# A change to a kernel

A Trainium2 kernel in raw Bass for eight cores. Each change is traced through the code before it is run; then its result is given, and at the end why.

## The inputs

From the reference program:

~~~python
kernel_name = 'mk_prb_d1_jaxref_1024_aeea22'
def setup_inputs(seed: int = 0):
    np.random.seed(seed)
    _w = jnp.asarray
    def _L0_attn_setup():
        import jax, jax.numpy as jnp
        import numpy as np
        NUM_HEADS = 16
        ENCODER_DIM = 1024
        HEAD_DIM = ENCODER_DIM // NUM_HEADS
        BATCH, SEQ_LEN = (2, 2048)
        def alibi_slopes(num_heads):
            x = (2.0 ** 8) ** (1.0 / num_heads)
            return jnp.asarray([1.0 / x ** (i + 1) for i in range(num_heads)], dtype=jnp.float32)
        key = jax.random.key(seed)
        ks = jax.random.split(key, 9)
        d = ENCODER_DIM
        s = 0.02
        return {'inputs': jax.random.normal(ks[0], (BATCH, SEQ_LEN, d), dtype=jnp.float32), 'Wq': jax.random.normal(ks[1], (d, d), dtype=jnp.float32) * s, 'bq': jax.random.normal(ks[2], (d,), dtype=jnp.float32) * s, 'Wk': jax.random.normal(ks[3], (d, d), dtype=jnp.float32) * s, 'bk': jax.random.normal(ks[4], (d,), dtype=jnp.float32) * s, 'Wv': jax.random.normal(ks[5], (d, d), dtype=jnp.float32) * s, 'bv': jax.random.normal(ks[6], (d,), dtype=jnp.float32) * s, 'Wo': jax.random.normal(ks[7], (d, d), dtype=jnp.float32) * s, 'bo': jax.random.normal(ks[8], (d,), dtype=jnp.float32) * s}
    _L0_attn_in = _L0_attn_setup()
    def _L0_ffn_setup():
        import jax, jax.numpy as jnp
        import numpy as np
        D_IN, D_HID = (1024, 4096)
        def _ternary(key, shape):
            return jax.random.randint(key, shape, -1, 2).astype(jnp.float32)
        def _tlin(x, w, s):
            return jnp.einsum('bsi,oi->bso', x, w) * s
        key = jax.random.key(seed)
        ks = jax.random.split(key, 12)
        inv = lambda fan: 1.0 / np.sqrt(fan).astype(np.float32)
        return {'x': jax.random.normal(ks[0], (4, 2048, D_IN), dtype=jnp.float32), 'w1_w': _ternary(ks[1], (D_HID, D_IN)), 'w1_s': jax.random.uniform(ks[2], (D_HID,), dtype=jnp.float32) * inv(D_IN), 'w2_w': _ternary(ks[3], (D_HID, D_IN)), 'w2_s': jax.random.uniform(ks[4], (D_HID,), dtype=jnp.float32) * inv(D_IN), 'h1_w': _ternary(ks[5], (D_HID, D_HID)), 'h1_s': jax.random.uniform(ks[6], (D_HID,), dtype=jnp.float32) * inv(D_HID), 'h2_w': _ternary(ks[7], (D_HID, D_HID)), 'h2_s': jax.random.uniform(ks[8], (D_HID,), dtype=jnp.float32) * inv(D_HID), 'w3_w': _ternary(ks[9], (D_IN, D_HID)), 'w3_s': jax.random.uniform(ks[10], (D_IN,), dtype=jnp.float32) * inv(D_HID)}
    _L0_ffn_in = _L0_ffn_setup()
    _d = {
        "L0_attn_inputs": _L0_attn_in["inputs"],
        "L0_attn_Wq": _L0_attn_in["Wq"],
        "L0_attn_bq": _L0_attn_in["bq"],
        "L0_attn_Wk": _L0_attn_in["Wk"],
        "L0_attn_bk": _L0_attn_in["bk"],
        "L0_attn_Wv": _L0_attn_in["Wv"],
        "L0_attn_bv": _L0_attn_in["bv"],
        "L0_attn_Wo": _L0_attn_in["Wo"],
        "L0_attn_bo": _L0_attn_in["bo"],
        "L0_ffn_w1_w": _L0_ffn_in["w1_w"],
        "L0_ffn_w1_s": _L0_ffn_in["w1_s"],
        "L0_ffn_w2_w": _L0_ffn_in["w2_w"],
        "L0_ffn_w2_s": _L0_ffn_in["w2_s"],
        "L0_ffn_h1_w": _L0_ffn_in["h1_w"],
        "L0_ffn_h1_s": _L0_ffn_in["h1_s"],
        "L0_ffn_h2_w": _L0_ffn_in["h2_w"],
        "L0_ffn_h2_s": _L0_ffn_in["h2_s"],
        "L0_ffn_w3_w": _L0_ffn_in["w3_w"],
        "L0_ffn_w3_s": _L0_ffn_in["w3_s"],
    }
    _x0 = _d["L0_attn_inputs"]
    _d["L0_attn_inputs"] = jax.random.normal(jax.random.fold_in(jax.random.key(seed), 1), (4, 4096, 1024), dtype=_x0.dtype)
    del _x0
    return _d
~~~

## The kernel

This version passes the check below. Parts that the changes do not touch are left out, as marked.

~~~python
import math
from contextlib import ExitStack
import numpy as np
import concourse.bass as bass
import concourse.mybir as mybir
from concourse.bass_utils import run_bass_kernel_spmd
F32 = mybir.dt.float32
BF16 = mybir.dt.bfloat16
AF = mybir.ActivationFunctionType
ALU = mybir.AluOpType
B, S, E, H, D = 4, 4096, 1024, 16, 64
DH, QC, NKT = 4096, 2048, 32
THRESH = 64.0
EPS = 1e-5
_xb = (2.0 ** 8) ** (1.0 / H)
SLOPES32 = [float(np.float32(1.0 / _xb ** (i + 1))) for i in range(H)]
def _kt0(h):
    lo = 3968.0 - THRESH / SLOPES32[h]
    return 0 if lo <= 0 else min(NKT - 1, int(math.ceil(lo / 128.0)))
KT0 = [_kt0(h) for h in range(H)]
NP = H // 2
PK0 = [min(KT0[2 * P], KT0[2 * P + 1]) for P in range(NP)]
P0 = [min(P for P in range(NP) if PK0[P] <= kt) for kt in range(NKT)]
KOFF = [sum(NKT - PK0[p] for p in range(P)) * 128 for P in range(NP)]
NPT = sum(NKT - k for k in PK0)
VOFF = [sum(NP - P0[k] for k in range(kt)) * 130 for kt in range(NKT)]
PAIR_ORDER = [7, 0, 6, 1, 5, 2, 4, 3]
BASE = 16512
XN_AT, XIN_AT, V_AT, K_AT, Q_AT, TAB_AT = 0, 65536, 81888, 116224, 150016, 182784
DYN_AT = TAB_AT + 3840
TOK = [(0, 342), (1024, 1366), (684, 1708)]
HN = [342, 342, 340]
A_SZ = 16 * 342 * 2
RAW_AT, T_AT, G_AT, X_AT = 76608, 92992, 125824, 169600
SLOT_OF = [i % 7 if i < 14 else (i - 14) % 3 for i in range(NKT)]
SLOT_NEXT = [next((j for j in range(i + 1, NKT) if SLOT_OF[j] == SLOT_OF[i]), None) for i in range(NKT)]
SLOT_USE = [sum(SLOT_OF[j] == SLOT_OF[i] for j in range(i + 1)) for i in range(NKT)]
def v_units(kt, hf):
    pa = max(P0[kt], 4 * hf)
    return [("V", kt, pa, 4 * hf + 4)] if pa < 4 * hf + 4 else []
def k_units(c, hf):
    return [("K", P, c, 0) for P in range(4 * hf + 3, 4 * hf - 1, -1) if PK0[P] < 4 * c + 4]
def tile_units(kt):
    u = v_units(kt, 1) + v_units(kt, 0)
    return u + k_units(kt // 4, 1) + k_units(kt // 4, 0) if kt % 4 == 0 else u
AFTER = [[] for _ in range(NKT)]
# ... lines 47 to 50 left out
for _i in range(6, NKT):
    AFTER[_i] = tile_units(33 - _i)
AFTER[31] = AFTER[31] + tile_units(1) + tile_units(0)
UNITS = [u for a in AFTER for u in a]
UNIT0 = [sum(len(a) for a in AFTER[:i]) for i in range(NKT)]
NU = len(UNITS)
V_DONE = {kt: max(n for n, u in enumerate(UNITS) if u[0] == "V" and u[1] == kt) + 1 for kt in range(NKT)}
BATCHES = [[(qc, P, k) for k in range(kt, min(kt + 2, NKT))]
           for qc in range(4) for P in PAIR_ORDER for kt in range(PK0[P], NKT, 2)]
NB = len(BATCHES)
def sides(P, kt):
    return [s for s in (0, 1) if kt >= KT0[2 * P + s]]
N0 = {}
_n = 0
for _b in BATCHES:
    for _ev in _b:
        N0[_ev] = _n
        _n += len(sides(_ev[1], _ev[2]))
NS = _n
GROUP = {(qc, P): qc * NP + k for qc in range(4) for k, P in enumerate(PAIR_ORDER)}
G_END = {GROUP[qc, P]: N0[qc, P, NKT - 1] + len(sides(P, NKT - 1)) for qc in range(4) for P in range(NP)}
G_OF = {GROUP[k]: k for k in GROUP}
G_BATCH = {GROUP[qc, P]: b + 1 for b, evs in enumerate(BATCHES) for qc, P, kt in evs if kt == NKT - 1}
G_DONE = {b: g for g, b in G_BATCH.items()}
M_OF, M_TR = {}, {}
_m = 0
for _b in range(NB + 2):
    for _ev in BATCHES[_b] if _b < NB else ():
        for _k in range(len(sides(_ev[1], _ev[2]))):
            M_OF[N0[_ev] + _k] = _m
            _m += 1
    if _b - 1 in G_DONE:
        M_TR[G_DONE[_b - 1]] = _m
        _m += 1
NM = _m
def filler_order():
    fill, ffn = [], [(k, u) for u in range(128) for k in ("w1", "w2")]
    urgent, todo = [], 0
    for b in range(NB):
        if b - 4 in G_DONE and G_DONE[b - 4] % NP == NP - 1:
            urgent += [("wo", G_DONE[b - 4] // NP * 8 + fo) for fo in range(8)]
        if urgent:
            fill.append(urgent.pop(0))
        else:
            fill.append(ffn[todo])
            todo += 1
    return fill + ffn[todo:] + [("wo", 24 + fo) for fo in range(8)]
FILL = filler_order()
NF = len(FILL)
FIDX = {t: f for f, t in enumerate(FILL)}
F_BANKS = [[6, 7][f % 2] if f < NB else [6, 7, 0, 1, 2, 5][(f - NB) % 6] for f in range(NF)]
F_LAST = {bk: max(f for f in range(NF) if F_BANKS[f] == bk) for bk in (0, 1, 2, 5, 6, 7)}
F_PREV = [max([g for g in range(f) if F_BANKS[g] == F_BANKS[f]], default=None) for f in range(NF)]
def store_pieces(tc):
    got = []
    for p in range(3):
        for t in range(2):
            a, b = max(tc * 512, TOK[p][t]), min(tc * 512 + 512, TOK[p][t] + HN[p])
            if a < b:
                got.append((p, t, a, b))
    return got
def u_of(u):
    return u // 2, 2 * (u // 64) + u % 2
HO_CNT = [sum(len(store_pieces(u_of(v)[1])) for v in range(u % 3, u + 1, 3)) for u in range(128)]
HO_END = [[HO_CNT[max(v for v in range(64 * T + 64) if v % 3 == k)] for k in range(3)] for T in range(2)]
def ac_of(w):
    return w % 2 if w < 24 else w - 24
AC_CNT = [sum(ac_of(v) == ac_of(w) for v in range(w + 1)) for w in range(32)]
LAYERS = [(p, y, j) for p in range(3) for y, m in ((0, 16), (1, 16), (2, 4)) for j in range(m)]
NJ = len(LAYERS)
JOF = {k: J for J, k in enumerate(LAYERS)}
HCNT = [sum(LAYERS[i][1] < 2 for i in range(J)) for J in range(NJ)]
OPS = ["h11", "h21", "h22", "t1", "t2", "t3", "t4"]
PRODUCTS = ["h11", "h21", "t4", "t2", "t3", "t1", "h22"]
C11, U2, U3, C21, U4, C22, C12 = range(7)
FREES = [None, C11, C21, U2, U3, C22, C12]
RESULTS = [("c11", C11, 0, 0), ("c21", C21, 1, 0), ("c22", C22, 1, 1), ("c12", C12, 0, 1)]
def build_nc():
    nc = bass.Bass("TRN2", target_bir_lowering=False)
    es = ExitStack()
    xk = nc.dram_tensor("xk", [NKT, 128, E], F32, kind="ExternalInput").ap()
    xT = nc.dram_tensor("xT", [8, 128, QC], F32, kind="ExternalInput").ap()
    WD = {n: nc.dram_tensor(n, [E, E], F32, kind="ExternalInput").ap() for n in ("Wq", "Wk", "Wv", "Wo")}
    cvec = nc.dram_tensor("cvec", [128, 200], F32, kind="ExternalInput").ap()
    w12 = nc.dram_tensor("w12", [32, 128, 2, 8, 128], F32, kind="ExternalInput").ap()
    h1sl = nc.dram_tensor("h1sl", [32, 128, 32, 128], F32, kind="ExternalInput").ap()
    h2sl = nc.dram_tensor("h2sl", [32, 128, 32, 128], F32, kind="ExternalInput").ap()
    w3sl = nc.dram_tensor("w3sl", [8, 128, 32, 128], F32, kind="ExternalInput").ap()
    out = nc.dram_tensor("out", [8, 128, QC], F32, kind="ExternalOutput").ap()
    h_d = nc.dram_tensor("h_d", [3, 2, 128, 32, 342], BF16, kind="Internal").ap()
    w3_d = nc.dram_tensor("w3_d", [8, 128, 32, 128], BF16, kind="Internal").ap()
    nc.alloc_sbuf_tensor("arena", [128, 106368], BF16)
    def sb(name, shape, dt, at):
        return nc.alloc_sbuf_tensor_at(name, shape, dt, offset=BASE + at).ap()
    XN = sb("XN", [128, 2, 2, 8, 1024], BF16, XN_AT)
    V = sb("V", [128, NPT * 130], BF16, V_AT)
    K = sb("K", [128, NPT * 128], BF16, K_AT)
    Q = sb("Q", [128, 4, 8, 512], BF16, Q_AT)
    Wk = sb("Wk", [128, 8, 1024], BF16, Q_AT)
    Wv = sb("Wv", [128, 8, 1024], BF16, Q_AT + 16384)
    cv = sb("cv", [128, 200], F32, TAB_AT)
    p2 = sb("p2", [128, 512], F32, TAB_AT + 800)
    ws = sb("ws", [128, 64], F32, TAB_AT + 2848)
    idb = sb("idb", [128, 128], BF16, TAB_AT + 3104)
    st = sb("st", [128, 4, 16], F32, TAB_AT + 3360)
    eps = sb("eps", [128, 1], F32, TAB_AT + 3616)
    xin = [sb(f"xin{i}", [128, 1024], F32, DYN_AT + 4096 * i if i < 3 else XIN_AT + 2048 + 4096 * (i - 3))
           for i in range(7)]
    xnb = [sb(f"xnb{i}", [128, 1024], BF16, DYN_AT + 12288 + 2048 * i if i < 2 else XIN_AT) for i in range(3)]
    idf = sb("idf", [128, 128], F32, DYN_AT + 24576)
    XV = [sb(f"XV{i}", [128, 8, 128], BF16, DYN_AT + 16384 + 2048 * i) for i in range(4)]
    Wq = sb("Wq", [128, 8, 1024], BF16, 49152)
    eT = [sb(f"eT{i}", [128, 512], BF16, DYN_AT + 1024 * i if i < 6 else 47104 + 1024 * (i - 6)) for i in range(8)]
    C = [sb(f"C{i}", [128, 4, 2, 64], BF16, DYN_AT + 6144 + 1024 * i) for i in range(2)]
    RC = sb("RC", [128, 2, 2, 4], F32, DYN_AT + 8192)
    TH = [sb(f"TH{i}", [128, 512], F32, DYN_AT + 14336 + 2048 * i) for i in range(2)]
    HO = [sb(f"HO{i}", [128, 512], BF16, DYN_AT + 18432 + 1024 * i) for i in range(3)]
    AC = [sb(f"AC{i}", [128, 512], F32, DYN_AT + 21504 + 2048 * i if i < 2 else 32768 + 2048 * (i - 2))
          for i in range(8)]
    W12 = [sb(f"W12{i}", [128, 2, 8, 128], BF16, 32768 + 4096 * i) for i in range(3)]
    Wo = sb("Wo", [128, 8, 1024], BF16, 49152)
    SETS = [{k: sb("B" + k, [128, 16, 342], BF16, at) for k, at in (
        ("t2", T_AT), ("t4", T_AT + A_SZ), ("t3", T_AT + 2 * A_SZ), ("h11", G_AT), ("h21", G_AT + A_SZ),
        ("h22", G_AT + 2 * A_SZ), ("t1", G_AT + 3 * A_SZ))},
        {k: sb("A" + k, [128, 16, 342], BF16, A_SZ * i) for i, k in enumerate(OPS)}]
    QW = {k: [sb(f"W{k}{i}", [128, 16, 128], BF16, at) for i, at in enumerate(two)] for k, two in (
        ("11", (RAW_AT, DYN_AT + 9632)), ("12", (RAW_AT + 4096, DYN_AT + 13728)),
# ... lines 178 to 180 left out
    R = {k: sb("R" + k, [128, 342], F32, DYN_AT + 1376 * i)
         for i, k in enumerate(("p1", "u2", "u3", "c11", "c12", "c21", "c22"))}
    TF = [sb(f"TF{i}", [128, 342], F32, TAB_AT + 800 + 1376 * i) for i in range(2)]
    PS2 = [nc.alloc_psum_tensor(f"PS{i}", [128, 1024], F32).ap() for i in range(4)]
    BK = [PS2[i // 2][:, (i % 2) * 512:(i % 2 + 1) * 512] for i in range(8)]
    def sem(n):
        return es.enter_context(nc.semaphore(n))
# ... lines 188 to 193 left out
    l_ho = [sem(f"l_ho{i}") for i in range(3)]
    l_ac = [sem(f"l_ac{i}") for i in range(8)]
    l_g = [sem(f"l_g{i}") for i in range(8)]
    l_cp = sem("l_cp")
    l_w3 = [sem(f"l_w3{i}") for i in range(8)]
    l_q = {k: [sem(f"l_q{k}{i}") for i in range(2)] for k in QW}
    l_o = [sem(f"l_o{i}") for i in range(4)]
    s_idf, s_sel, s_idb = sem("s_idf"), sem("s_sel"), sem("s_idb")
    s_bn, s_ag, s_sd, s_rc, s_ap = sem("s_bn"), sem("s_ag"), sem("s_sd"), sem("s_rc"), sem("s_ap")
    s_tr, s_ev, s_xv, s_u, s_ue = sem("s_tr"), sem("s_ev"), sem("s_xv"), sem("s_u"), sem("s_ue")
    s_tab, s_ones = sem("s_tab"), sem("s_ones")
    s_q, s_qa, s_qd = sem("s_q"), sem("s_qa"), sem("s_qd")
    s_qk, s_exp, s_av, s_ca, s_cb = sem("s_qk"), sem("s_exp"), sem("s_av"), sem("s_ca"), sem("s_cb")
    s_rd, s_tp = sem("s_rd"), sem("s_tp")
    s_f, s_th, s_tm, s_fd = sem("s_f"), sem("s_th"), sem("s_tm"), sem("s_fd")
    s_gs, s_pr, s_sm, s_p1, s_cm = sem("s_gs"), sem("s_pr"), sem("s_sm"), sem("s_p1"), sem("s_cm")
    s_ac, s_df, s_ct = sem("s_ac"), sem("s_df"), sem("s_ct")
    ones = V.rearrange("p (t s c) -> p t s c", s=2, c=65)[:, :, :, 64:65]
    RING = [0, 1, 2, 5]
    def side_bank(s):
        return BK[3 + s][:, 0:260].rearrange("p (b c) -> p b c", c=65)
    def own(d, qc):
        return XN[:, 0, qc // 2, d, (qc % 2) * 512:(qc % 2 + 1) * 512]
    def xn_at(kt):
        c0 = (kt % 16) * 64
        return XN[:, :, kt // 16, :, c0:c0 + 64]
    def unit_bank(n):
        return 3 + n % 5
    def q_evict_count(m, par):
        return sum(PAIR_ORDER[v % 8] % 2 == par for v in range(m + 1))
    Q_LAST = {unit_bank(NU + m): m for m in range(27, 32)}
    def operands(p, y):
        return SETS[(p + y) % 2]
    def arrived(e, k, J):
        e.wait_ge(l_q[k][J % 2], 16 * (J // 2 + 1))
    def tensor_program(e):
        e.wait_ge(s_idb, 1)
        for i in range(NKT):
# ... lines 232 to 235 left out
            for d in range(8):
                t = e.transpose(pt[:, d * 128:(d + 1) * 128], xnb[i % 3][:, d * 128:(d + 1) * 128], idb[:, :])
            t.then_inc(s_tr, 1)
            for n, (kind, a, b, c) in enumerate(AFTER[i], UNIT0[i]):
                bank = BK[unit_bank(n)]
                if n >= 5:
                    e.wait_ge(s_ue, n - 4)
                if kind == "V":
                    kt, pa, pb = a, b, c
                    e.wait_ge(l_wv[pa // 4], 16)
                    e.wait_ge(s_xv, 32 - kt)
                    for d in range(8):
# ... lines 248 to 259 left out
                t.then_inc(s_u, 1)
        def q_evicted(m):
            if PAIR_ORDER[m % 8] % 2 == 0:
                e.wait_ge(s_qa, q_evict_count(m, 0))
            else:
                e.wait_ge(s_qd, q_evict_count(m, 1))
        e.wait_ge(l_wq, 16)
        for m in range(32):
            qc, P = m // 8, PAIR_ORDER[m % 8]
            if m < 5:
                e.wait_ge(s_ue, NU + m - 4)
            else:
                q_evicted(m - 5)
# ... lines 273 to 276 left out
        def fill(f, lo, hi):
            kind, k = FILL[f]
            bank = BK[F_BANKS[f]]
            if lo == 0:
# ... lines 281 to 286 left out
                if kind == "wo" and k % 8 == 0:
                    e.wait_ge(l_wo, 16)
                    e.wait_ge(s_exp, M_TR[k + 7] + 1)
            for i in range(lo, hi):
                if kind == "wo":
                    qc, fo = k // 8, k % 8
                    t = e.matmul(bank, Wo[:, i, fo * 128:(fo + 1) * 128], Q[:, qc, i, :], start=(i == 0), stop=(i == 7))
                else:
                    j, tc = u_of(k)
                    t = e.matmul(bank, W12[j % 3][:, 0 if kind == "w1" else 1, i, :], own(i, tc),
                                 start=(i == 0), stop=(i == 7))
            if hi == 8:
                t.then_inc(s_f, 1)
        def scores(qc, P, kt):
            n = N0[qc, P, kt]
            ko = KOFF[P] + (kt - PK0[P]) * 128
            if kt == PK0[P]:
                q_evicted(8 * qc + PAIR_ORDER.index(P))
            if n >= 4:
                e.wait_ge(s_exp, M_OF[n] + len(sides(P, kt)) - 4)
            elif n == 2:
                q_evicted(Q_LAST[5])
            for k, s in enumerate(sides(P, kt)):
                e.matmul(BK[RING[M_OF[n + k] % 4]], K[64 * s:64 * s + 64, ko:ko + 128],
                         Q[64 * s:64 * s + 64, qc, P, :], start=True, stop=True,
                         tile_position=(64 * s, 0)).then_inc(s_qk, 1)
        def values(qc, P, kt):
            n, g = N0[qc, P, kt], GROUP[qc, P]
            for k, s in enumerate(sides(P, kt)):
                first = kt == KT0[2 * P + s]
                e.wait_ge(s_exp, M_OF[n + k] + 1)
                if first and g:
                    e.wait_ge((s_ca, s_cb)[s], g)
                elif first:
                    q_evicted(Q_LAST[3 + s])
                vo = VOFF[kt] + (P - P0[kt]) * 130 + 65 * s
                for qb in range(4):
                    t = e.matmul(side_bank(s)[:, qb, :], eT[(n + k) % 8][:, 128 * qb:128 * qb + 128], V[:, vo:vo + 65],
                                 start=(first and qb == 0), stop=(kt == NKT - 1), skip_group_check=True)
                t.then_inc(s_av, 1)
        def transposed(g):
            e.wait_ge(s_exp, M_TR[g] - 3)
            e.wait_ge(s_cb, g + 1)
            bank = BK[RING[M_TR[g] % 4]].bitcast(BF16)
            for qb in range(4):
                t = e.transpose(bank[:, 128 * qb:128 * qb + 128], C[g % 2][:, qb, :, :].rearrange("p s r -> p (s r)"), idb[:, :])
            t.then_inc(s_tp, 1)
        e.wait_ge(s_ones, 3)
        e.wait_ge(s_ue, NU)
        for b in range(NB + 1):
            prev = BATCHES[b - 1] if b else []
            if b < NB:
                for ev in BATCHES[b]:
                    scores(*ev)
                fill(b, 0, 4)
# ... lines 342 to 353 left out
        transposed(31)
        e.wait_ge(s_exp, NM)
        for f in range(NB + 2, NF):
            fill(f, 0, 8)
        for J, (p, y, j) in enumerate(LAYERS):
            n, ops = HN[p], operands(p, y)
            W = [QW[k][J % 2] for k in ("11", "12", "22")] + [X2, QW["21"][J % 2], X1, QW["12"][J % 2]]
            for r in range(7):
                q = 7 * J + r
                bank = BK[q % 8]
                if q < 8:
                    if q in F_LAST:
                        e.wait_ge(s_fd, F_LAST[q] + 1)
                    else:
                        e.wait_ge((s_ca, s_cb)[q - 3], 32)
                elif (q - 8) % 7 == 0:
                    e.wait_ge(s_p1, (q - 8) // 7 + 1)
                else:
                    e.wait_ge(s_cm, (q - 8) // 7 * 7 + FREES[(q - 8) % 7] + 1)
                if r < 3:
                    arrived(e, ("11", "12", "22")[r], J)
                else:
                    e.wait_ge(s_sm, 8 * J + (4, 6, 2, 8)[r - 3])
                if j == 0 and y == 0:
                    if r < 2:
                        e.wait_ge(l_g[2 + 4 * r], 16 * (p + 1))
# ... lines 380 to 389 left out
    def scalar_program(e):
        def deviation(i):
            s = st[:, i % 4, :]
            e.wait_ge(s_ag, i + 1)
            e.activation(s[:, 14:15], s[:, 13:14], AF.Sqrt, bias=eps[:, 0:1], scale=1.0).then_inc(s_sd, 1)
        e.wait_ge(l_cv, 16)
        for i in range(3):
            deviation(i)
        for i in range(NKT):
            if i + 3 < NKT:
                deviation(i + 3)
            e.wait_ge(s_tr, i + 1)
            e.copy(xn_at(31 - i).rearrange("p h d r -> p d h r"),
                   BK[i % 2].bitcast(BF16).rearrange("p (d h r) -> p d h r", h=2, r=64)).then_inc(s_ev, 1)
            for n, (kind, a, b, c) in enumerate(AFTER[i], UNIT0[i]):
                bank = BK[unit_bank(n)]
                e.wait_ge(s_u, n + 1)
                if kind == "V":
                    kt, pa, m = a, b, c - b
                    vo = VOFF[kt] + (pa - P0[kt]) * 130
                    e.copy(V[:, vo:vo + m * 130].rearrange("p (m c) -> p m c", c=65)[:, :, 0:64],
                           bank[:, 0:m * 128].rearrange("p (m r) -> p m r", r=64)).then_inc(s_ue, 1)
                else:
                    P, cb = a, b
                    t0, t1 = max(4 * cb, PK0[P]), 4 * cb + 4
                    ko, w = KOFF[P] + (t0 - PK0[P]) * 128, (t1 - t0) * 128
                    e.activation(K[:, ko:ko + w].rearrange("p (t h r) -> p h t r", h=2, r=64),
                                 bank[:, 0:w].rearrange("p (h t r) -> p h t r", h=2, r=64), AF.Identity,
                                 bias=cv[:, P:P + 1], scale=1.0).then_inc(s_ue, 1)
        e.wait_ge(s_u, NU)
        for m in range(32):
            qc, P = m // 8, PAIR_ORDER[m % 8]
            if P % 2 == 0:
                e.wait_ge(s_q, m + 1)
                e.activation(Q[:, qc, P, :], BK[unit_bank(NU + m)], AF.Identity, bias=cv[:, 8 + P:9 + P],
                             scale=1.0).then_inc(s_qa, 1)
        def gate(f):
            kind, k = FILL[f]
            if kind == "w1":
                j, tc = u_of(k)
                e.wait_ge(s_f, f + 1)
                if k >= 2:
                    e.wait_ge(s_fd, FIDX["w2", k - 2] + 1)
                e.activation(TH[k % 2][:, :], BK[F_BANKS[f]], AF.Tanh, bias=0.0,
                             scale=ws[:, j % 32:j % 32 + 1]).then_inc(s_th, 1)
        e.wait_ge(s_q, 32)
        e.wait_ge(s_tab, 1)
        def context(g):
            qc, P = G_OF[g]
            e.wait_ge(s_tp, g + 1)
            e.activation(Q[:, qc, P, :], BK[RING[M_TR[g] % 4]].bitcast(BF16)[:, 0:512], AF.Identity,
                         bias=cv[:, 144 + P:145 + P], scale=1.0).then_inc(s_exp, 1)
        for b in range(NB + 1):
            if b < NB:
                for qc, P, kt in BATCHES[b]:
                    n = N0[qc, P, kt]
                    for k, s in enumerate(sides(P, kt)):
                        h = 2 * P + s
                        e.wait_ge(s_qk, n + k + 1)
                        e.activation(eT[(n + k) % 8][:, :], BK[RING[M_OF[n + k] % 4]], AF.Exp,
                                     bias=p2[:, h * 32 + kt:h * 32 + kt + 1], scale=0.125).then_inc(s_exp, 1)
            if b - 1 in G_DONE:
                context(G_DONE[b - 1])
            if b < NB:
                gate(b)
        gate(NB)
        gate(NB + 1)
        context(31)
        for f in range(NB + 2, NF - 8):
            gate(f)
        def result(J, r):
            p, y, j = LAYERS[J]
            name, of, hf, t = RESULTS[r]
            n, R_ = HN[p], R[RESULTS[r][0]]
            e.wait_ge(s_cm, 7 * J + of + 1)
            if y < 2:
                c0 = (80, 112)[y] + j + 16 * hf
                e.activation(R_[:, 0:n], R_[:, 0:n], AF.Gelu, bias=0.0, scale=cv[:, c0:c0 + 1]).then_inc(s_ac, 1)
            else:
                c0 = 160 + j + 4 * hf
                e.activation(R_[:, 0:n], R_[:, 0:n], AF.Identity, bias=0.0, scale=cv[:, c0:c0 + 1]).then_inc(s_ac, 1)
        for J, (p, y, j) in enumerate(LAYERS):
            n, into = HN[p], operands(p, y + 1)
# ... lines 473 to 475 left out
            else:
                e.wait_ge(s_av, NS)
            e.copy(R["p1"][:, 0:n], BK[7 * J % 8][:, 0:n]).then_inc(s_p1, 1)
            for r in range(4):
                result(J, r)
                if y < 2 and r < 3:
                    e.wait_ge(s_ac, 4 * J + r + 1)
                    e.copy(into[("h11", "h21", "h22")[r]][:, j, 0:n], R[RESULTS[r][0]][:, 0:n]).then_inc(s_ct, 1)
            if y < 2:
                e.wait_ge(s_df, 4 * HCNT[J] + 1)
                e.copy(into["t3"][:, j, 0:n], TF[0][:, 0:n]).then_inc(s_ct, 1)
                e.wait_ge(s_df, 4 * HCNT[J] + 3)
                e.copy(into["t2"][:, j, 0:n], TF[1][:, 0:n]).then_inc(s_ct, 1)
    def vector_program(e):
        def statistics(i):
            s, x = st[:, i % 4, :], xin[SLOT_OF[i]]
            e.wait_ge(l_x[SLOT_OF[i]], 16 * SLOT_USE[i])
            if i >= 4:
                e.wait_ge(s_ap, i - 3)
            e.bn_stats(s[:, 0:6], x[:, 0:512])
            e.bn_stats(s[:, 6:12], x[:, 512:1024]).then_inc(s_bn, 1)
            e.wait_ge(s_bn, i + 1)
            e.bn_aggr(s[:, 12:14], s[:, 0:12]).then_inc(s_ag, 1)
        def normalise(i):
            s = st[:, i % 4, :]
            e.wait_ge(s_sd, i + 1)
            e.reciprocal(s[:, 15:16], s[:, 14:15]).then_inc(s_rc, 1)
            e.wait_ge(s_rc, i + 1)
            if i >= 3:
                e.wait_ge(s_tr, i - 2)
            e.tensor_scalar(xnb[i % 3][:, :], xin[SLOT_OF[i]][:, :], s[:, 12:13], s[:, 15:16],
                            ALU.subtract, ALU.mult).then_inc(s_ap, 1)
        def ones_at(k0, k1):
            return ones[:, VOFF[k0] // 130:VOFF[k1] // 130, :, :]
        e.memset(eps[:, :], EPS)
        e.memset(idf[:, :], 1.0).then_inc(s_idf, 1)
        for i in range(3):
            statistics(i)
        for i in range(2):
            normalise(i)
        for i in range(NKT):
            if i + 3 < NKT:
                statistics(i + 3)
            if i + 2 < NKT:
                normalise(i + 2)
            if i == 14:
                e.memset(ones_at(0, 3), 1.0).then_inc(s_ones, 1)
            if i == 1:
                e.memset(ones[:, VOFF[3] // 130:, :, :], 1.0).then_inc(s_ones, 1)
                e.wait_ge(l_cv, 16)
                for h in range(H):
                    e.tensor_scalar(p2[:, h * 32:(h + 1) * 32], cv[:, 168:200], -4095.0, SLOPES32[h],
                                    ALU.add, ALU.mult)
                e.tensor_scalar(ws[:, 0:32], cv[:, 16:48], 0.5, None, ALU.mult).then_inc(s_ones, 1)
                e.wait_ge(s_ones, 2)
                e.tensor_tensor(ws[:, 32:64], ws[:, 0:32], cv[:, 48:80], ALU.mult).then_inc(s_tab, 1)
        e.wait_ge(s_u, NU)
        for m in range(32):
            qc, P = m // 8, PAIR_ORDER[m % 8]
            if P % 2 == 1:
                e.wait_ge(s_q, m + 1)
                e.tensor_scalar(Q[:, qc, P, :], BK[unit_bank(NU + m)], cv[:, 8 + P:9 + P], None,
                                ALU.add).then_inc(s_qd, 1)
        def normalised(g):
            e.wait_ge(s_av, G_END[g])
            if g >= 2:
                e.wait_ge(s_tp, g - 1)
            for s in range(2):
                e.reciprocal(RC[:, g % 2, s, :], side_bank(s)[:, :, 64]).then_inc(s_rd, 1)
            for s in range(2):
                e.wait_ge(s_rd, 2 * g + s + 1)
                e.tensor_tensor(C[g % 2][:, :, s, :], side_bank(s)[:, :, 0:64],
                                RC[:, g % 2, s, :].unsqueeze(2).to_broadcast([128, 4, 64]), ALU.mult
                                ).then_inc((s_ca, s_cb)[s], 1)
        def finish_fill(f):
            kind, k = FILL[f]
            bank = BK[F_BANKS[f]]
            if kind == "w1":
                e.wait_ge(s_th, k + 1)
                e.scalar_tensor_tensor(TH[k % 2][:, :], TH[k % 2][:, :], 1.0, bank, ALU.add, ALU.mult).then_inc(s_fd, 1)
            elif kind == "w2":
                hid = u_of(k)[0] % 32
# ... lines 558 to 561 left out
                e.scalar_tensor_tensor(HO[k % 3][:, :], bank, ws[:, 32 + hid:33 + hid], TH[k % 2][:, :],
                                       ALU.mult, ALU.mult).then_inc(s_fd, 1)
            else:
                fo, a = k % 8, ac_of(k)
                e.wait_ge(s_f, f + 1)
                if AC_CNT[k] > 1:
                    e.wait_ge(l_ac[a], 16 * (AC_CNT[k] - 1))
                e.tensor_scalar(AC[a][:, :], bank, cv[:, 152 + fo:153 + fo], None, ALU.add).then_inc(s_fd, 1)
        e.wait_ge(s_q, 32)
        for b in range(NB + 1):
# ... lines 572 to 575 left out
        def operand_sums(p, k):
# ... lines 577 to 579 left out
            if what == 0:
                e.wait_ge(l_g[0 + half], 16 * (p + 1))
                e.wait_ge(l_g[4 + half], 16 * (p + 1))
                e.tensor_tensor(ops["t3"][:, c, :], h22, h12, ALU.subtract).then_inc(s_gs, 1)
            elif what == 1:
                e.wait_ge(l_g[2 + half], 16 * (p + 1))
                e.wait_ge(s_gs, 16 * p + k - 3)
                e.tensor_tensor(ops["t2"][:, c, :], ops["t3"][:, c, :], h11, ALU.add).then_inc(s_gs, 1)
            elif what == 2:
                e.wait_ge(l_g[6 + half], 16 * (p + 1))
                e.wait_ge(s_gs, 16 * p + k - 3)
                e.tensor_tensor(ops["t4"][:, c, :], ops["t2"][:, c, :], h21, ALU.subtract).then_inc(s_gs, 1)
            else:
                e.wait_ge(s_gs, 16 * p + k - 11)
                e.tensor_tensor(ops["t1"][:, c, :], h12, h11, ALU.subtract).then_inc(s_gs, 1)
        e.wait_ge(s_av, NS)
        for f in range(NB, NF):
            finish_fill(f)
            operand_sums(0, f - NB)
        def half_sum(J, k, h):
# ... lines 600 to 604 left out
            if k == 1:
                if h == 0:
# ... lines 607 to 610 left out
                    else:
                        e.wait_ge(s_f, NF)
                e.tensor_tensor(s1, w21, w22, ALU.add).then_inc(s_sm, 1)
            elif k == 2:
                if h == 0:
# ... lines 616 to 618 left out
                e.wait_ge(s_sm, 8 * J + 1 + h)
                e.tensor_tensor(s2, s1, w11, ALU.subtract).then_inc(s_sm, 1)
            elif k == 3:
                e.tensor_tensor(w21, w11, w21, ALU.subtract).then_inc(s_sm, 1)
            else:
                if h == 0:
                    arrived(e, "12", J)
                    e.wait_ge(s_pr, 7 * J + 2)
                e.wait_ge(s_sm, 8 * J + 3 + h)
                e.tensor_tensor(w12_, w12_, s2, ALU.subtract).then_inc(s_sm, 1)
        def combine(J, dst, a, prod, op):
            n = HN[LAYERS[J][0]]
            bank = BK[(7 * J + prod) % 8]
            e.wait_ge(s_pr, 7 * J + prod + 1)
            e.tensor_tensor(R[dst][:, 0:n], R[a][:, 0:n], bank[:, 0:n], op).then_inc(s_cm, 1)
        def result_used(J, r):
            if LAYERS[J][1] == 2:
                e.wait_ge(l_o[r], 16 * (J + 1 - HCNT[J]))
            elif r < 3:
                e.wait_ge(s_ct, 5 * HCNT[J] + r + 1)
            else:
                e.wait_ge(s_df, 4 * HCNT[J] + 2)
# ... lines 641 to 643 left out
        for J, (p, y, j) in enumerate(LAYERS):
            n, c, into = HN[p], 7 * J, operands(p, y + 1)
            extra = iter(range(16)) if y == 2 and p < 2 else iter(())
            def some(m):
                for _ in range(m):
                    k = next(extra_all, None)
                    if k is not None:
                        operand_sums(p + 1, k)
# ... lines 652 to 688 left out
            if y < 2:
# ... lines 690 to 693 left out
                if d:
                    e.wait_ge(s_ct, 5 * HCNT[J])
                e.tensor_tensor(t3, h22, h12, ALU.subtract).then_inc(s_df, 1)
                e.tensor_tensor(into["t1"][:, j, 0:n], h12, h11, ALU.subtract).then_inc(s_df, 1)
                e.wait_ge(s_df, d + 1)
                e.tensor_tensor(t2, t3, h11, ALU.add).then_inc(s_df, 1)
                e.wait_ge(s_df, d + 3)
                e.tensor_tensor(into["t4"][:, j, 0:n], t2, h21, ALU.subtract).then_inc(s_df, 1)
            half_sum(J + 1, 2, 1)
            if y == 2 and j == 3:
                some(16)
    def gpsimd_program(e):
# ... lines 706 to 710 left out
        def load_kv_weights(hf):
            c = slice(512 * hf, 512 * hf + 512)
            e.dma_start(Wv[:, :, c], WD["Wv"][:, c].rearrange("(d p) j -> p d j", p=128)).then_inc(l_wv[hf], 16)
            e.dma_start(Wk[:, :, c], WD["Wk"][:, c].rearrange("(d p) j -> p d j", p=128)).then_inc(l_wk[hf], 16)
# ... lines 715 to 728 left out
        def load_gated(j):
            e.dma_start(W12[j % 3][:, :, :, :], w12[j % 32]).then_inc(l_w12[j % 3], 16)
# ... lines 731 to 735 left out
        def load_quarter(k, J):
            _, y, j = LAYERS[J]
            slab = (h1sl, h2sl, w3_d)[y][j + (int(k[0]) - 1) * (16, 16, 4)[y]]
            if y == 2:
                e.wait_ge(l_w3[j + (int(k[0]) - 1) * 4], 16)
            c = 16 * (int(k[1]) - 1)
            e.dma_start(QW[k][J % 2][:, :, :], slab[:, c:c + 16, :]).then_inc(l_q[k][J % 2], 16)
        def after_fill(f):
# ... lines 744 to 751 left out
            elif kind == "wo":
# ... lines 753 to 755 left out
                e.dma_start(out[k % 8][:, k // 8 * 512:k // 8 * 512 + 512], AC[ac_of(k)][:, :],
                            accum_op=ALU.add).then_inc(l_ac[ac_of(k)], 16)
        for b in range(NB + 1):
            if b in G_DONE and G_OF[G_DONE[b]] == (3, 4):
# ... lines 760 to 764 left out
        for f in range(NB, NF):
            after_fill(f)
        e.wait_ge(s_f, NF)
        e.wait_ge(s_fd, NF)
        for q in range(3):
            e.wait_ge(l_ho[q], 16 * HO_END[1][q])
# ... lines 771 to 774 left out
        def store_result(J, r):
            p, y, j = LAYERS[J]
            if y == 2:
                name, _, hf, t = RESULTS[r]
                e.wait_ge(s_ac, 4 * J + r + 1)
                e.dma_start(out[j + 4 * hf][:, TOK[p][t]:TOK[p][t] + HN[p]], R[name][:, 0:HN[p]],
                            accum_op=ALU.add).then_inc(l_o[r], 16)
        for J in range(NJ):
            if J + 2 < NJ:
# ... lines 784 to 799 left out
        def load_x(i):
            e.dma_start(xin[SLOT_OF[i]][:, :], xk[31 - i]).then_inc(l_x[SLOT_OF[i]], 16)
# ... lines 802 to 816 left out
        def after_fill(f):
            kind, k = FILL[f]
            if kind == "w2":
                j, tc = u_of(k)
                e.wait_ge(s_fd, f + 1)
                for p, t, a, b in store_pieces(tc):
                    e.dma_start(h_d[p][t][:, j % 32, a - TOK[p][t]:b - TOK[p][t]],
                                HO[k % 3][:, a - tc * 512:b - tc * 512]).then_inc(l_ho[k % 3], 16)
        def load_gated_values(p):
            ops = operands(p, 0)
            for half in range(2):
                c = slice(8 * half, 8 * half + 8)
                for q, (k, hf, t) in enumerate((("t1", 0, 1), ("h11", 0, 0), ("h22", 1, 1), ("h21", 1, 0))):
                    e.dma_start(ops[k][:, c, 0:HN[p]], h_d[p][t][:, 16 * hf + 8 * half:16 * hf + 8 * half + 8, 0:HN[p]]
                                ).then_inc(l_g[2 * q + half], 16)
# ... lines 832 to 854 left out
        def _(e):
            sync_program(e)
        @blk.gpsimd
        def _(e):
            gpsimd_program(e)
        @blk.tensor
        def _(e):
            tensor_program(e)
        @blk.scalar
        def _(e):
            scalar_program(e)
        @blk.vector
        def _(e):
            vector_program(e)
    es.close()
    return nc
def own_rows(par):
    return (np.arange(NKT)[:, None] * 128 + par * 64 + np.arange(64)[None, :]).reshape(-1)
# ... lines 873 to 875 left out
    def col(n, k):
        return np.asarray(ins[n], f32).reshape(k, 128).T
    def slab(w):
        o, i = w.shape
        return np.ascontiguousarray(np.asarray(w, f32).reshape(o // 128, 128, i // 128, 128).transpose(0, 3, 2, 1))
# ... lines 881 to 904 left out
def kernel(**inputs):
    in_maps = make_inputs(inputs)
    nc = build_nc()
    res = run_bass_kernel_spmd(nc, in_maps, core_ids=list(range(8)))
    o = np.empty((B, S, E), dtype=np.float32)
    for c in range(8):
        o[c // 2, own_rows(c % 2)] = res.results[c]["out"].reshape(E, QC).T
    return o
~~~

## The check

Each version is built for the chip and then run in the instruction-level simulator with its race detector on. The run must end, and the outputs must be finite and agree with the reference within bounds. A version can fail by a data race, a semaphore race, a deadlock, NaN or inf, wrong values, a read of memory that it has not written, or a refusal by the build. The simulator fills memory that was never written with NaN and refuses most reads of bytes that still belong to an earlier tile.

## Change 1, to the kernel above

~~~diff
--- before.py
+++ after.py
@@ -23,10 +23,10 @@
 P0 = [min(P for P in range(NP) if PK0[P] <= kt) for kt in range(NKT)]
 KOFF = [sum(NKT - PK0[p] for p in range(P)) * 128 for P in range(NP)]
 NPT = sum(NKT - k for k in PK0)
-VOFF = [sum(NP - P0[k] for k in range(kt)) * 130 for kt in range(NKT)]
+VOFF = [sum(NP - P0[k] for k in range(kt)) * 132 for kt in range(NKT)]
 PAIR_ORDER = [7, 0, 6, 1, 5, 2, 4, 3]
 BASE = 16512
-XN_AT, XIN_AT, V_AT, K_AT, Q_AT, TAB_AT = 0, 65536, 81888, 116224, 150016, 182784
+XN_AT, XIN_AT, V_AT, K_AT, Q_AT, TAB_AT = 0, 65536, 81376, 116224, 150016, 182784
 DYN_AT = TAB_AT + 3840
 TOK = [(0, 342), (1024, 1366), (684, 1708)]
 HN = [342, 342, 340]
@@ -72,13 +72,21 @@
 G_OF = {GROUP[k]: k for k in GROUP}
 G_BATCH = {GROUP[qc, P]: b + 1 for b, evs in enumerate(BATCHES) for qc, P, kt in evs if kt == NKT - 1}
 G_DONE = {b: g for g, b in G_BATCH.items()}
-M_OF, M_TR = {}, {}
-_m = 0
+EXPS, PAIR_OF, M_OF, M_TR = [], {}, {}, {}
+_m = _x = 0
 for _b in range(NB + 2):
+    _got = []
     for _ev in BATCHES[_b] if _b < NB else ():
-        for _k in range(len(sides(_ev[1], _ev[2]))):
-            M_OF[N0[_ev] + _k] = _m
-            _m += 1
+        _k = len(sides(_ev[1], _ev[2]))
+        if _k == 1 and _got and _got[-1][1] == 1:
+            _got[-1][1] = 2
+        else:
+            _got.append([N0[_ev], _k])
+    EXPS.append(_got)
+    for _n0, _k in _got:
+        for _i in range(_k):
+            M_OF[_n0 + _i], PAIR_OF[_n0 + _i] = _m, (_x, _i)
+        _m, _x = _m + 1, _x + 1
     if _b - 1 in G_DONE:
         M_TR[G_DONE[_b - 1]] = _m
         _m += 1
@@ -98,8 +106,8 @@
 FILL = filler_order()
 NF = len(FILL)
 FIDX = {t: f for f, t in enumerate(FILL)}
-F_BANKS = [[6, 7][f % 2] if f < NB else [6, 7, 0, 1, 2, 5][(f - NB) % 6] for f in range(NF)]
-F_LAST = {bk: max(f for f in range(NF) if F_BANKS[f] == bk) for bk in (0, 1, 2, 5, 6, 7)}
+F_BANKS = [[6, 7][f % 2] if f < NB else [6, 7, 0, 1, 2, 3][(f - NB) % 6] for f in range(NF)]
+F_LAST = {bk: max(f for f in range(NF) if F_BANKS[f] == bk) for bk in (0, 1, 2, 3, 6, 7)}
 F_PREV = [max([g for g in range(f) if F_BANKS[g] == F_BANKS[f]], default=None) for f in range(NF)]
 def store_pieces(tc):
     got = []
@@ -143,7 +151,7 @@
     def sb(name, shape, dt, at):
         return nc.alloc_sbuf_tensor_at(name, shape, dt, offset=BASE + at).ap()
     XN = sb("XN", [128, 2, 2, 8, 1024], BF16, XN_AT)
-    V = sb("V", [128, NPT * 130], BF16, V_AT)
+    V = sb("V", [128, NPT * 132], BF16, V_AT)
     K = sb("K", [128, NPT * 128], BF16, K_AT)
     Q = sb("Q", [128, 4, 8, 512], BF16, Q_AT)
     Wk = sb("Wk", [128, 8, 1024], BF16, Q_AT)
@@ -160,9 +168,10 @@
     idf = sb("idf", [128, 128], F32, DYN_AT + 24576)
     XV = [sb(f"XV{i}", [128, 8, 128], BF16, DYN_AT + 16384 + 2048 * i) for i in range(4)]
     Wq = sb("Wq", [128, 8, 1024], BF16, 49152)
-    eT = [sb(f"eT{i}", [128, 512], BF16, DYN_AT + 1024 * i if i < 6 else 47104 + 1024 * (i - 6)) for i in range(8)]
+    eT = [sb(f"eT{i}", [128, 1024], BF16, DYN_AT + 2048 * i if i < 3 else 47104) for i in range(4)]
     C = [sb(f"C{i}", [128, 4, 2, 64], BF16, DYN_AT + 6144 + 1024 * i) for i in range(2)]
     RC = sb("RC", [128, 2, 2, 4], F32, DYN_AT + 8192)
+    DN = sb("DN", [128, 2, 2, 4], F32, DYN_AT + 8256)
     TH = [sb(f"TH{i}", [128, 512], F32, DYN_AT + 14336 + 2048 * i) for i in range(2)]
     HO = [sb(f"HO{i}", [128, 512], BF16, DYN_AT + 18432 + 1024 * i) for i in range(3)]
     AC = [sb(f"AC{i}", [128, 512], F32, DYN_AT + 21504 + 2048 * i if i < 2 else 32768 + 2048 * (i - 2))
@@ -201,17 +210,23 @@
     s_idf, s_sel, s_idb = sem("s_idf"), sem("s_sel"), sem("s_idb")
     s_bn, s_ag, s_sd, s_rc, s_ap = sem("s_bn"), sem("s_ag"), sem("s_sd"), sem("s_rc"), sem("s_ap")
     s_tr, s_ev, s_xv, s_u, s_ue = sem("s_tr"), sem("s_ev"), sem("s_xv"), sem("s_u"), sem("s_ue")
-    s_tab, s_ones = sem("s_tab"), sem("s_ones")
+    s_p2, s_F, s_tab, s_ones, s_hi, s_den = (sem(k) for k in ("s_p2", "s_F", "s_tab", "s_ones", "s_hi", "s_den"))
     s_q, s_qa, s_qd = sem("s_q"), sem("s_qa"), sem("s_qd")
     s_qk, s_exp, s_av, s_ca, s_cb = sem("s_qk"), sem("s_exp"), sem("s_av"), sem("s_ca"), sem("s_cb")
-    s_rd, s_tp = sem("s_rd"), sem("s_tp")
+    s_dn, s_rd, s_tp = sem("s_dn"), sem("s_rd"), sem("s_tp")
     s_f, s_th, s_tm, s_fd = sem("s_f"), sem("s_th"), sem("s_tm"), sem("s_fd")
     s_gs, s_pr, s_sm, s_p1, s_cm = sem("s_gs"), sem("s_pr"), sem("s_sm"), sem("s_p1"), sem("s_cm")
     s_ac, s_df, s_ct = sem("s_ac"), sem("s_df"), sem("s_ct")
-    ones = V.rearrange("p (t s c) -> p t s c", s=2, c=65)[:, :, :, 64:65]
-    RING = [0, 1, 2, 5]
+    F = p2.rearrange("p (h k) -> p h k", k=NKT)
+    def v_at(kt, P):
+        return VOFF[kt] + (P - P0[kt]) * 132
     def side_bank(s):
-        return BK[3 + s][:, 0:260].rearrange("p (b c) -> p b c", c=65)
+        return BK[4 + s][:, 0:264].rearrange("p (b c) -> p b c", c=66)
+    def tile_at(n):
+        return BK[M_OF[n] % 2 * 2 + PAIR_OF[n][1]]
+    def exp_at(n):
+        x, i = PAIR_OF[n]
+        return eT[x % 4][:, 512 * i:512 * i + 512]
     def own(d, qc):
         return XN[:, 0, qc // 2, d, (qc % 2) * 512:(qc % 2 + 1) * 512]
     def xn_at(kt):
@@ -302,12 +317,12 @@
             ko = KOFF[P] + (kt - PK0[P]) * 128
             if kt == PK0[P]:
                 q_evicted(8 * qc + PAIR_ORDER.index(P))
-            if n >= 4:
-                e.wait_ge(s_exp, M_OF[n] + len(sides(P, kt)) - 4)
+            if M_OF[n] >= 2:
+                e.wait_ge(s_exp, M_OF[n] - 1)
             elif n == 2:
-                q_evicted(Q_LAST[5])
+                q_evicted(Q_LAST[3])
             for k, s in enumerate(sides(P, kt)):
-                e.matmul(BK[RING[M_OF[n + k] % 4]], K[64 * s:64 * s + 64, ko:ko + 128],
+                e.matmul(tile_at(n + k), K[64 * s:64 * s + 64, ko:ko + 128],
                          Q[64 * s:64 * s + 64, qc, P, :], start=True, stop=True,
                          tile_position=(64 * s, 0)).then_inc(s_qk, 1)
         def values(qc, P, kt):
@@ -318,20 +333,20 @@
                 if first and g:
                     e.wait_ge((s_ca, s_cb)[s], g)
                 elif first:
-                    q_evicted(Q_LAST[3 + s])
-                vo = VOFF[kt] + (P - P0[kt]) * 130 + 65 * s
+                    q_evicted(Q_LAST[4 + s])
+                vo = v_at(kt, P) + 66 * s
                 for qb in range(4):
-                    t = e.matmul(side_bank(s)[:, qb, :], eT[(n + k) % 8][:, 128 * qb:128 * qb + 128], V[:, vo:vo + 65],
+                    t = e.matmul(side_bank(s)[:, qb, :], exp_at(n + k)[:, 128 * qb:128 * qb + 128], V[:, vo:vo + 66],
                                  start=(first and qb == 0), stop=(kt == NKT - 1), skip_group_check=True)
                 t.then_inc(s_av, 1)
         def transposed(g):
-            e.wait_ge(s_exp, M_TR[g] - 3)
+            e.wait_ge(s_exp, M_TR[g] - 1)
             e.wait_ge(s_cb, g + 1)
-            bank = BK[RING[M_TR[g] % 4]].bitcast(BF16)
+            bank = BK[M_TR[g] % 2 * 2].bitcast(BF16)
             for qb in range(4):
                 t = e.transpose(bank[:, 128 * qb:128 * qb + 128], C[g % 2][:, qb, :, :].rearrange("p s r -> p (s r)"), idb[:, :])
             t.then_inc(s_tp, 1)
-        e.wait_ge(s_ones, 3)
+        e.wait_ge(s_den, 32)
         e.wait_ge(s_ue, NU)
         for b in range(NB + 1):
             prev = BATCHES[b - 1] if b else []
@@ -365,7 +380,7 @@
                     if q in F_LAST:
                         e.wait_ge(s_fd, F_LAST[q] + 1)
                     else:
-                        e.wait_ge((s_ca, s_cb)[q - 3], 32)
+                        e.wait_ge((s_ca, s_cb)[q - 4], 32)
                 elif (q - 8) % 7 == 0:
                     e.wait_ge(s_p1, (q - 8) // 7 + 1)
                 else:
@@ -401,14 +416,21 @@
             e.wait_ge(s_tr, i + 1)
             e.copy(xn_at(31 - i).rearrange("p h d r -> p d h r"),
                    BK[i % 2].bitcast(BF16).rearrange("p (d h r) -> p d h r", h=2, r=64)).then_inc(s_ev, 1)
+            if i == 1:
+                e.wait_ge(s_p2, 16)
+                e.activation(p2[:, :], p2[:, :], AF.Exp, bias=0.0, scale=1.0).then_inc(s_F, 1)
+            if i == 2:
+                e.wait_ge(s_F, 1)
             for n, (kind, a, b, c) in enumerate(AFTER[i], UNIT0[i]):
                 bank = BK[unit_bank(n)]
                 e.wait_ge(s_u, n + 1)
                 if kind == "V":
                     kt, pa, m = a, b, c - b
-                    vo = VOFF[kt] + (pa - P0[kt]) * 130
-                    e.copy(V[:, vo:vo + m * 130].rearrange("p (m c) -> p m c", c=65)[:, :, 0:64],
-                           bank[:, 0:m * 128].rearrange("p (m r) -> p m r", r=64)).then_inc(s_ue, 1)
+                    for k in range(2 * m):
+                        vo, h = v_at(kt, pa) + 66 * k, 2 * pa + k
+                        t = e.activation(V[:, vo:vo + 64], bank[:, 64 * k:64 * k + 64], AF.Identity, bias=0.0,
+                                         scale=F[:, h, kt:kt + 1])
+                    t.then_inc(s_ue, 1)
                 else:
                     P, cb = a, b
                     t0, t1 = max(4 * cb, PK0[P]), 4 * cb + 4
@@ -437,17 +459,14 @@
         def context(g):
             qc, P = G_OF[g]
             e.wait_ge(s_tp, g + 1)
-            e.activation(Q[:, qc, P, :], BK[RING[M_TR[g] % 4]].bitcast(BF16)[:, 0:512], AF.Identity,
+            e.activation(Q[:, qc, P, :], BK[M_TR[g] % 2 * 2].bitcast(BF16)[:, 0:512], AF.Identity,
                          bias=cv[:, 144 + P:145 + P], scale=1.0).then_inc(s_exp, 1)
         for b in range(NB + 1):
             if b < NB:
-                for qc, P, kt in BATCHES[b]:
-                    n = N0[qc, P, kt]
-                    for k, s in enumerate(sides(P, kt)):
-                        h = 2 * P + s
-                        e.wait_ge(s_qk, n + k + 1)
-                        e.activation(eT[(n + k) % 8][:, :], BK[RING[M_OF[n + k] % 4]], AF.Exp,
-                                     bias=p2[:, h * 32 + kt:h * 32 + kt + 1], scale=0.125).then_inc(s_exp, 1)
+                for n, k in EXPS[b]:
+                    e.wait_ge(s_qk, n + k)
+                    e.activation(eT[PAIR_OF[n][0] % 4][:, 0:512 * k], PS2[M_OF[n] % 2][:, 0:512 * k], AF.Exp,
+                                 bias=0.0, scale=0.125).then_inc(s_exp, 1)
             if b - 1 in G_DONE:
                 context(G_DONE[b - 1])
             if b < NB:
@@ -505,8 +524,6 @@
                 e.wait_ge(s_tr, i - 2)
             e.tensor_scalar(xnb[i % 3][:, :], xin[SLOT_OF[i]][:, :], s[:, 12:13], s[:, 15:16],
                             ALU.subtract, ALU.mult).then_inc(s_ap, 1)
-        def ones_at(k0, k1):
-            return ones[:, VOFF[k0] // 130:VOFF[k1] // 130, :, :]
         e.memset(eps[:, :], EPS)
         e.memset(idf[:, :], 1.0).then_inc(s_idf, 1)
         for i in range(3):
@@ -518,17 +535,23 @@
                 statistics(i + 3)
             if i + 2 < NKT:
                 normalise(i + 2)
-            if i == 14:
-                e.memset(ones_at(0, 3), 1.0).then_inc(s_ones, 1)
             if i == 1:
-                e.memset(ones[:, VOFF[3] // 130:, :, :], 1.0).then_inc(s_ones, 1)
                 e.wait_ge(l_cv, 16)
                 for h in range(H):
                     e.tensor_scalar(p2[:, h * 32:(h + 1) * 32], cv[:, 168:200], -4095.0, SLOPES32[h],
-                                    ALU.add, ALU.mult)
+                                    ALU.add, ALU.mult).then_inc(s_p2, 1)
                 e.tensor_scalar(ws[:, 0:32], cv[:, 16:48], 0.5, None, ALU.mult).then_inc(s_ones, 1)
-                e.wait_ge(s_ones, 2)
+                e.wait_ge(s_ones, 1)
                 e.tensor_tensor(ws[:, 32:64], ws[:, 0:32], cv[:, 48:80], ALU.mult).then_inc(s_tab, 1)
+        e.wait_ge(s_F, 1)
+        e.wait_ge(s_tr, NKT)
+        for kt in range(NKT):
+            cols = V[:, v_at(kt, P0[kt]):v_at(kt, NP)].rearrange("p (h c) -> p h c", c=66)
+            e.tensor_copy(cols[:, :, 64], F[:, 2 * P0[kt]:16, kt]).then_inc(s_hi, 1)
+        for kt in range(NKT):
+            cols = V[:, v_at(kt, P0[kt]):v_at(kt, NP)].rearrange("p (h c) -> p h c", c=66)
+            e.wait_ge(s_hi, kt + 1)
+            e.tensor_tensor(cols[:, :, 65], F[:, 2 * P0[kt]:16, kt], cols[:, :, 64], ALU.subtract).then_inc(s_den, 1)
         e.wait_ge(s_u, NU)
         for m in range(32):
             qc, P = m // 8, PAIR_ORDER[m % 8]
@@ -541,7 +564,10 @@
             if g >= 2:
                 e.wait_ge(s_tp, g - 1)
             for s in range(2):
-                e.reciprocal(RC[:, g % 2, s, :], side_bank(s)[:, :, 64]).then_inc(s_rd, 1)
+                e.tensor_reduce(DN[:, g % 2, s, :], side_bank(s)[:, :, 64:66], mybir.AxisListType.X, ALU.add).then_inc(s_dn, 1)
+            for s in range(2):
+                e.wait_ge(s_dn, 2 * g + s + 1)
+                e.reciprocal(RC[:, g % 2, s, :], DN[:, g % 2, s, :]).then_inc(s_rd, 1)
             for s in range(2):
                 e.wait_ge(s_rd, 2 * g + s + 1)
                 e.tensor_tensor(C[g % 2][:, :, s, :], side_bank(s)[:, :, 0:64],
~~~

### Trace

1. The diff in order:
 - VOFF stride 130→132; V_AT 81888→81376; V has NPT*132 columns.
 - New EXPS and PAIR_OF; M_OF counts exps, not sides.
 - F_BANKS and F_LAST: bank 5→3.
 - eT: four of 1024 columns; new DN.
 - New s_p2, s_F, s_hi, s_den, s_dn; ones and RING removed; side banks 3,4→4,5.
 - scores, values, transposed and the layer bank wait re-indexed.
 - Scalar: p2 exponentiated in place, V scaled by F per head, exp over up to two banks with bias 0.
 - Vector: ones memsets removed, s_p2 added, hi/lo denominator columns, tensor_reduce before the reciprocal.

2. Space. KT0 = 31,30,30,29,29,27,26,23,20,15,9,0,0,0,0,0, so PK0 = 30,29,27,23,15,0,0,0 and NPT = 2+3+5+9+17+96 = 132. V takes 132*132*2 = 34848 bytes; 81376+34848 = 116224 = K_AT, an exact fit. DN (64 bytes) lies at DYN+8256, directly after RC. It shares bytes with R["c22"] (1376*6 = 8256) and with the old xin2. R["c22"] is first written by `combine` on Vector, after the last DN read, whose s_rd Vector itself waits for. eT[3] is 47104..49152, ending where Wq and Wo start.

3. Does the lowered V run into xin6? xin6 is 79872..83968. VOFF[3] = 9*132, so tile 3 starts at 81376+2376 = 83752, now 216 bytes inside xin6; before, it started at 84228. Slot 6 serves i = 6 and 13 only. Tile 3 is a unit of AFTER[30]. By then Scalar has run deviation(31), which waits `s_ag >= 32`, and statistics(31) waited `s_ap >= 28`, so the normalise(13) read is over. The old early memset from VOFF[3] onward would have struck xin6, but it is gone: the new column writes follow `e.wait_ge(s_tr, NKT)` and all normalise calls. xin5 ends at 79872. No collision.

4. Is F ready before V is scaled by it? Vector's 16 tensor_scalars bring s_p2 to 16; Scalar waits 16, exponentiates, and increments s_F. `if i == 2: e.wait_ge(s_F, 1)` precedes AFTER[2]. A V unit in AFTER[1] would read F with no wait. The lines that fill AFTER[0..5] are left out; the printed rule tile_units(33-i) would put tile 31 at i = 2. That point stays unseen.
 Could Scalar and Vector block each other at i = 1? Vector reaches p2 after statistics(4), which needs s_ap 1, and normalise(3), which needs s_sd 4 (deviation(3), Scalar trip 0) and s_tr 1. Neither depends on Scalar passing the s_p2 wait.

5. V columns. A pair holds 2*66 columns: 64 values, hi, lo. Scalar writes v_at+66k .. +64 for k < 2m with h = 2*pa+k, and only the last call increments s_ue; the Trainium skill states that ScalarE's queue is strict FIFO. `scale=F[:, h, kt:kt+1]` is a [128,1] fp32 operand, which ACTIVATE takes. Vector's `cols` for kt=0 has (8-5)*2 = 6 heads against F[:, 10:16]; for kt=31, 16 against F[:, 0:16]. lo waits s_hi kt+1. Tensor waits s_den 32 and s_ue NU before any value matmul. Scalar and Vector writes share no bytes. Every column that is read has been written.

6. Values. F = exp((pos-4095)*slope); at worst inside the active range it is about e^-154, which becomes 0 where the old exponential was also negligible. Far inactive entries (-2896) become 0, not inf. exp(0.125*score) without bias stays moderate on normalised inputs with 0.02 weights. Numerator and denominator carry the same F, with hi+lo keeping the denominator accurate. The key 4095 has F = 1, so no denominator vanishes.

7. Ring of two PSUM slots. First batch (qc 0, P 7, kt 0,1): EXPS = [0,2],[2,2], M = 0,1; n=0 uses banks 0,1 and n=2 banks 2,3. Bank 3 last served a Q unit: n==2 has M=1, so the elif runs `q_evicted(Q_LAST[3])`. Side banks 4,5 wait Q_LAST[4+s]. For M=2: s_exp >= 1, meaning exp 0 has finished with banks 0,1. Generally s_exp >= M-1 frees slot M-2. A transpose in slot M_TR%2 waits M_TR-1 likewise, and context's increment takes the same index in Scalar's order: exps(b), then context(G_DONE[b-1]). NM counts all of them.
 Single sides: P 0 gives kt 30 one side, kt 31 two, hence [n,1],[n+1,2]. P 3 starts at kt 23 with one side, 24 with one, merged into [n,2]; both scores carry one M, in different banks, and exp waits `s_qk >= n+2`. A lone exp reads only 512 columns, so never an unwritten half.

8. Does the shallower ring deadlock? If batch b ends with transpose index T and the next batch's two events are two-sided, its first event T+1 needs index T-1, and its second, T+2, needs T: context done, hence the transpose issued in Tensor's trip b. With both events two-sided, the old wait for the second event was M_OF+2-4, which also required the context index. The placement in Tensor's loop is left out, but the requirement on it is the same number in both versions.

9. eT reuse without an s_av wait. Exp x writes slot x%4. Scores of batch b follow values of batch b-2 on Tensor, by the prev = BATCHES[b-1] structure, and the Trainium skill says matmuls complete in program order; s_qk therefore implies those reads are over. Live slots belong to batches b-1 and b, at most 2+2 = 4. The ring is exactly full, not over.

10. normalised: tensor_reduce reads [128,4,2] from PSUM into fp32 [128,4]; one PSUM input is legal. s_dn reaches 2g+1 and 2g+2, each waited before its reciprocal. s_ca and s_cb still rise after the last read of banks 4 and 5, and values of the next group wait on them. The argument order (axis, op) of tensor_reduce cannot be settled from these lines.

11. Tail. Fills from NB+2 follow `s_exp >= NM`, so banks 0..3 have been read. Banks 4,5 in the layers fall outside F_LAST and wait (s_ca, s_cb)[q-4] >= 32. s_ones now totals 1, and its one printed wait asks for 1. The exp output of 1024 columns spans two banks as input, which the Trainium skill allows on trn2.

12. Weighing. No printed line yields a race, an unwritten read or a cycle. The riskiest new access is tile 3 of V inside xin6, closed by deviation(31)'s `s_ag` wait and Vector's `s_tr` wait. Residual doubt is on the unseen AFTER lines and the tensor_reduce call. The forecast is a pass.

Verdict before the run: it passes the check (chance of passing: 83 in 100).

### Result

The version passed the check. It also gave the right result on a Trainium2 chip.

## Why change 1 passed

A near version failed with a data race:

~~~text
RaceCondition: Single-core race (core 0)
READ(p2_50) without proper synchronization with prior op WRITE(p2_50) which is Activation instruction #8, but this READ is only synchronized with Activation instructions through #5.
Prior Instruction I-26517 : ACT Activation out=[dt.float32@p2_50_set:[[512, 128], [1, 512]]] in=[dt.float32@p2_50_set:[[512, 128], [1, 512]], 0, 1, 0] func=ActivationFunctionType.Exp  update:S[s_tab]++1
Current Instruction I-26524 : ACT Activation out=[dt.bfloat16@V_44_set+16896:[[17424, 128], [1, 64]]] in=[dt.float32@PS1_set+512:[[1024, 128], [1, 64]], 0, dt.float32@p2_50_set+287:[[512, 128], [1, 1]], 0] func=ActivationFunctionType.Identity 
~~~

From that version to this one:

~~~diff
--- before.py
+++ after.py
@@ -211,5 +211,5 @@
     s_bn, s_ag, s_sd, s_rc, s_ap = sem("s_bn"), sem("s_ag"), sem("s_sd"), sem("s_rc"), sem("s_ap")
     s_tr, s_ev, s_xv, s_u, s_ue = sem("s_tr"), sem("s_ev"), sem("s_xv"), sem("s_u"), sem("s_ue")
-    s_p2, s_tab, s_ones, s_hi, s_den = sem("s_p2"), sem("s_tab"), sem("s_ones"), sem("s_hi"), sem("s_den")
+    s_p2, s_F, s_tab, s_ones, s_hi, s_den = (sem(k) for k in ("s_p2", "s_F", "s_tab", "s_ones", "s_hi", "s_den"))
     s_q, s_qa, s_qd = sem("s_q"), sem("s_qa"), sem("s_qd")
     s_qk, s_exp, s_av, s_ca, s_cb = sem("s_qk"), sem("s_exp"), sem("s_av"), sem("s_ca"), sem("s_cb")
@@ -419,7 +419,7 @@
             if i == 1:
                 e.wait_ge(s_p2, 16)
-                e.activation(p2[:, :], p2[:, :], AF.Exp, bias=0.0, scale=1.0).then_inc(s_tab, 1)
+                e.activation(p2[:, :], p2[:, :], AF.Exp, bias=0.0, scale=1.0).then_inc(s_F, 1)
             if i == 2:
-                e.wait_ge(s_tab, 1)
+                e.wait_ge(s_F, 1)
             for n, (kind, a, b, c) in enumerate(AFTER[i], UNIT0[i]):
                 bank = BK[unit_bank(n)]
@@ -456,5 +456,5 @@
                              scale=ws[:, j % 32:j % 32 + 1]).then_inc(s_th, 1)
         e.wait_ge(s_q, 32)
-        e.wait_ge(s_tab, 2)
+        e.wait_ge(s_tab, 1)
         def context(g):
             qc, P = G_OF[g]
@@ -544,5 +544,5 @@
                 e.wait_ge(s_ones, 1)
                 e.tensor_tensor(ws[:, 32:64], ws[:, 0:32], cv[:, 48:80], ALU.mult).then_inc(s_tab, 1)
-        e.wait_ge(s_tab, 1)
+        e.wait_ge(s_F, 1)
         e.wait_ge(s_tr, NKT)
         for kt in range(NKT):
~~~

The place most easily broken is the read of F by Scalar's V copies. `p2` is exponentiated in place by Scalar, and the `scale=F[:, h, kt:kt+1]` reads follow on the same engine. In the near version `s_tab` rose twice: from that Exp and from Vector's `tensor_tensor` on `ws`. Vector's increment waits for nothing Scalar's Exp does, so it alone could meet `wait_ge(s_tab, 1)`.

The message names the pair: I-26517, Exp over all of `p2_50`, with `update:S[s_tab]++1`, and I-26524, which reads element 287 of `p2`. 287 = 8*32+31 is head 8, tile 31. The output at V+16896 = 16368+528 is tile 31, pair 4, and PS1+512 is bank 3, so this is unit 0. The read counted as ordered only through Activation #5; Exp is #8.

Here `s_F` has one producer, so `wait_ge(s_F, 1)` can mean only that Exp finished. Vector's hi copy waits on it too, and `s_tab` keeps one producer and a wait of 1.

The deciding rule comes from the message and the code: program order on one engine does not order this read after the write, and a count of 1 on a semaphore with two producers on different engines, neither of which waits for the other, proves neither. The Trainium skill reports a ScalarE accumulator output read stale as the next op's `scale`. The near version on a chip: not run.

The trace in hindsight. The forecast was right. Step 4 decided it, through the Exp's `s_F` and the wait at i == 2; it did not observe that a count shared with Vector would break it.
Step 6 is false: "at worst inside the active range it is about e^-154". With the assumed positions the worst is head 1, tile 30: -255*0.5 = -127.5.
Step 8 is false: "the requirement on it is the same number in both versions". After pair 6's transpose T, pair 5's one-sided tiles 0 and 1 follow; the second waits T now, T-1 before.
Step 4 left AFTER[1] open, steps 8 and 9 rest on left-out Tensor lines, and step 6 on the left-out `make_inputs`. The pass settles for the simulator the AFTER[1] doubt and the `tensor_reduce` argument order.

To carry over. When a table is rewritten in place and then read as an operand on the same engine, check that the wait before the read asks for a count that cannot be met without that write, not one that another engine can meet first.
